# Binarised 3x3 convolution, group normalisation and 7x7 involution, each with residual

A Trainium2 kernel in raw Bass, and a series of changes to it. Each change is traced through the code, then its result is given.

The kernel handles two images at a time on 128 partitions, and each engine runs its own stream; on ScalarE, TensorE and VectorE it has a loop over 15 steps and a final step for the sixteenth pair. The front of a pair takes a mean, signs the input, convolves the signs on TensorE into `Mbank`, adds the scaled result to `xs`, normalises it, and stores fp16 high and low parts in `S`. The back forms `R` through `reduce` and ReLU, transposes patches of `S` into `X`, multiplies them by the tap weights in `Ybank`, scales by `R` into `prod`, sums in `Obank`, gathers into `osb` and adds the result to `xs` for the store. The front of pair p + 1 overlaps the back of pair p. Semaphores with counts that grow over the whole run order every hand-over of a buffer between engines.

## The inputs

The reference program's inputs, by name, type and shape:

~~~text
x: float32 [32, 64, 56, 56]
L0_conv_weight: float32 [64, 64, 3, 3]
L0_conv_scale: float32 [64]
L1_conv_v_reduce: float32 [16, 64]
L1_conv_g_reduce: float32 [16]
L1_conv_b_reduce: float32 [16]
L1_conv_bn_gamma: float32 [16]
L1_conv_bn_beta: float32 [16]
L1_conv_bn_mean: float32 [16]
L1_conv_bn_var: float32 [16]
L1_conv_v_span: float32 [784, 16]
L1_conv_g_span: float32 [784]
L1_conv_b_span: float32 [784]
~~~

## The kernel

This version passes the check below.

~~~python
from contextlib import ExitStack
import concourse.bass as bass
from concourse import mybir
F32 = mybir.dt.float32
F16 = mybir.dt.float16
BF16 = mybir.dt.bfloat16
U32 = mybir.dt.uint32
ALU = mybir.AluOpType
ACT = mybir.ActivationFunctionType
AX = mybir.AxisListType
B, C, H, W = 32, 64, 56, 56
PAIRS = B // 2
HW = H * W
GROUPS, GC = 16, 4
O = 16
K, PAD = 7, 3
TAPS = K * K
PY, PX = 2, 8
POS = PY * PX
IY, IX = PY + K - 1, PX + K - 1
PATCH = IY * IX
STRIPS = W // PX
ROWS = H + 2 * PAD
STRIP = ROWS * IX
Q = 4
JY = H // (PY * Q)
J = JY * STRIPS
UNIT = 2 * J * GC
HALF = J * GC
CR = 8
CHUNKS = H // CR
CW = CR * W
XS, WS = 256.0, 1024.0
EPS = 1e-5
TINY = 1e-30
C_ID, C_SEL = 0, 128
C_G = C_SEL + POS * PATCH
C_E = C_G + 128
C_R = C_E + 56
C_N = C_R + 2 * 64
P_SCALE, P_G, P_B, P_GAMMA, P_BETA, P_MEAN, P_VAR, P_VT = range(8)
P_ROW = P_VT + O
P_CONV = P_ROW + C
P_N = P_CONV + 9 * C
LOADS, ZEROS = 16 * 9, 4
FRONT_M, BACK_M = CHUNKS + 3, JY
T_ALL = 2 * Q * JY
T_ON_DVE = [n % 5 in (0, 2, 4) for n in range(T_ALL)]
CONV_AFTER = {3: (0,), 4: (1,), 5: (2, 3), 6: (4, 5), 7: (6,)}
def build(nc, x, consts, params, span, gb_all, vr_all, out, pairs=PAIRS):
    xv = x.rearrange("(p b) c h w -> p (b c) (h w)", b=2)
    ov = out.rearrange("(p b) c h w -> p (b c) (h w)", b=2)
    steps = pairs - 1
    with ExitStack() as ctx:
        def sb(name, shape, dt=F32):
            return ctx.enter_context(nc.sbuf_tensor(name, shape, dt))
        def sem(name):
            return ctx.enter_context(nc.semaphore(name))
        X = sb("patches", [128, 2 * Q * J * 128], F16)
        wspan = sb("wspan", [128, 2 * GROUPS * PY * 128], F16)
        wbias = sb("wbias", [128, 2 * GROUPS, 48], F16)
        S = sb("strips", [128, 2, STRIPS * STRIP], F16)
        xs = sb("xs", [128, 2 * HW])
        xn = sb("xn", [128, 2, H * IX])
        R = sb("relu", [128, PY, Q, 2, J])
        prod = sb("prod", [128, Q, PY * UNIT])
        osb = sb("osb", [128, J, C])
        ident = sb("ident", [128, 128], F16)
        gmat = sb("gmat", [128, 128])
        esum = sb("esum", [128, 56])
        back = sb("back", [128, 2, 64])
        convw = sb("convw", [128, 9, 128], BF16)
        wred = sb("wred", [128, 2, 240], F16)
        scale = sb("scale", [128, 1])
        red_scale = sb("red_scale", [128, 1])
        red_bias = sb("red_bias", [128, 1])
        alpha = sb("alpha", [128, 1])
        sm = sb("small", [128, 64])
        bn = sb("bn", [128, CHUNKS, 6])
        mv = sb("mv", [128, 2])
        sgn = S[:, 1, 0:(H + 2) * (W + 2)].bitcast(BF16)
        sgn3 = sgn.rearrange("p (h w) -> p h w", w=W + 2)
        Ybank = [ctx.enter_context(nc.psum_tensor(f"ybank{i}", [128, PY, 512], F32)) for i in range(2)]
        Obank = [ctx.enter_context(nc.psum_tensor(f"obank{i}", [128, 512], F32)) for i in range(2)]
        Mbank = [ctx.enter_context(nc.psum_tensor(f"mbank{i}", [128, 512], F32)) for i in range(2)]
        Xv = X[:].rearrange("k (l q j p) -> k l q j p", l=2, q=Q, p=128)
        Wv = wspan[:].rearrange("k (l g d m) -> k l g d m", l=2, g=GROUPS, d=PY)
        setup_loaded = sem("setup_loaded")
        zeroed = sem("zeroed")
        setup_sqrt_in = sem("setup_sqrt_in")
        setup_sqrt_out = sem("setup_sqrt_out")
        convw_ready = sem("convw_ready")
        taps_ready = sem("taps_ready")
        sel_ready = sem("sel_ready")
        sel_read = sem("sel_read")
        chain = sem("chain")
        x_loaded = sem("x_loaded")
        stored = sem("stored")
        sum_ready = sem("sum_ready")
        m_ready = sem("m_ready")
        m_read = sem("m_read")
        nmean_ready = sem("nmean_ready")
        sgn_zeroed = sem("sgn_zeroed")
        sgn_ready = sem("sgn_ready")
        stats_ready = sem("stats_ready")
        var_ready = sem("var_ready")
        std_ready = sem("std_ready")
        affine_ready = sem("affine_ready")
        low_zeroed = sem("low_zeroed")
        high_strip = sem("high_strip")
        low_strip = sem("low_strip")
        r_ready = sem("r_ready")
        r_done = sem("r_done")
        t_ready = sem("t_ready")
        t_act = sem("t_act")
        t_dve = sem("t_dve")
        y_ready = sem("y_ready")
        prod_done = sem("prod_done")
        osum_done = sem("osum_done")
        o_ready = sem("o_ready")
        o_done = sem("o_done")
        out_added = sem("out_added")
        def slot(p):
            return xs[:, bass.ds((p % 2) * HW, HW)]
        def front_use(p, k):
            if isinstance(p, int):
                return k if p == 0 else FRONT_M + (FRONT_M + BACK_M) * (p - 1) + k
            return (p - 1) * (FRONT_M + BACK_M) + FRONT_M + k
        def back_use(p, k, last):
            return p * (FRONT_M + BACK_M) + (FRONT_M if last else 2 * FRONT_M) + k
        def known(eng, value):
            return value if isinstance(value, int) else eng.to_reg(value)
        def tbank(n):
            return Ybank[(n % 4) // 2][:, n % 2, 0:STRIPS * 64].bitcast(F16)
        def tplace(n):
            return n // (Q * JY), n // JY % Q, n % JY
        def strip_range(s):
            return (PAD if s == 0 else 0), (IX - PAD if s == STRIPS - 1 else IX)
        def strip(part, s):
            return S[:, part, s * STRIP + PAD * IX:s * STRIP + (PAD + H) * IX].rearrange("p (h w) -> p h w", w=IX)
        def xn3(s):
            return xn[:, s % 2, :].rearrange("p (h w) -> p h w", w=IX)
        def patch_rows(part, q, jy):
            return Xv[0:PATCH, part, q, STRIPS * jy:STRIPS * (jy + 1), :].rearrange("k j p -> k (j p)")
        DVE_BEFORE = [sum(T_ON_DVE[:n]) for n in range(T_ALL + 1)]
        N_DVE, N_ACT = DVE_BEFORE[T_ALL], T_ALL - DVE_BEFORE[T_ALL]
        tmp = X[:].bitcast(F32)
        t_id, t_sel = tmp[:, 0:128], tmp[0:TAPS, 128:128 + POS * PATCH]
        t_span = tmp[0:TAPS, 2048:2048 + GROUPS * (O + 2)]
        t_gb = tmp[:, 2560:2560 + 2 * TAPS * GROUPS]
        t_vr = tmp[:, 4224:4224 + O * C]
        t_par = tmp[:, 5376:5376 + P_N]
        t_sq = tmp[0:TAPS, 6272:6528]
        t_ss = tmp[0:TAPS, 6528:6544]
        t_rt = tmp[0:TAPS, 6560:6576]
        t_rs = tmp[0:TAPS, 6592:6608]
        t_u = tmp[0:TAPS, 6624:6640]
        t_w = tmp[0:TAPS, 6656:6912]
        t_b = tmp[0:TAPS, 6912:6928]
        t_row = tmp[:, 6944:7008]
        t_vw = tmp[:, 7040:7056]
        t_sel16 = X[0:TAPS, 16384:16384 + POS * PATCH]
        t_w16 = X[0:TAPS, 18432:18432 + 512].rearrange("t (l n) -> t l n", l=2)
        t_b16 = X[0:TAPS, 19200:19232].rearrange("t (l n) -> t l n", l=2)
        def col(i):
            return sm[:, i:i + 1]
        (S_SUM, S_NMEAN, S_GM, S_D, S_T, S_VE, S_SD, S_Y, S_U, S_RS, S_NB) = range(11)
        block = ctx.enter_context(nc.Block())
        @block.sync
        def _(sp):
            for dst, src in ((t_id, consts[:, C_ID:C_ID + 128]), (t_sel, consts[0:TAPS, C_SEL:C_G]),
                             (gmat[:], consts[:, C_G:C_E]), (esum[:], consts[:, C_E:C_R]),
                             (back[:].rearrange("p a b -> p (a b)"), consts[:, C_R:C_N]), (t_span, span),
                             (t_par, params), (t_gb, gb_all.broadcast_to((128, 2 * TAPS * GROUPS))),
                             (t_vr, vr_all.broadcast_to((128, O * C)))):
                sp.dma_start(dst, src).then_inc(setup_loaded, 16)
            sp.dma_start(xs[:, 0:HW], xv[0]).then_inc(x_loaded, 16)
            sp.wait_ge(x_loaded, 16)
            sp.dma_start(xs[:, HW:2 * HW], xv[1]).then_inc(x_loaded, 16)
            def step(p, load_next):
                sp.wait_ge(out_added, p + 1)
                sp.dma_start(ov[p], slot(p)).then_inc(stored, 16)
                sp.wait_ge(stored, 16 * (p + 1))
                if load_next:
                    sp.wait_ge(x_loaded, 16 * (p + 2))
                    sp.dma_start(slot(p), xv[p + 2]).then_inc(x_loaded, 16)
            if pairs > 2:
                with sp.Fori(0, pairs - 2) as p:
                    step(p, True)
            step(pairs - 2, False)
            step(pairs - 1, False)
        @block.gpsimd
        def _(pool):
            pool.memset(S[:].rearrange("p l n -> p (l n)").bitcast(U32), 0).then_inc(zeroed, 1)
            pool.memset(wbias[:].rearrange("p a b -> p (a b)").bitcast(U32), 0).then_inc(zeroed, 1)
            pool.memset(wred[:].rearrange("p a b -> p (a b)").bitcast(U32), 0).then_inc(zeroed, 1)
            pool.memset(convw[:].rearrange("p a b -> p (a b)").bitcast(U32), 0).then_inc(zeroed, 1)
            pool.wait_ge(zeroed, ZEROS)
            def front(p):
                transposed = known(pool, T_ALL * p)
                pool.wait_ge(zeroed, ZEROS)
                pool.wait_ge(t_ready, transposed)
                pool.memset(sgn.bitcast(U32), 0).then_inc(sgn_zeroed, 1)
                convolved = known(pool, front_use(p, CHUNKS) + 1)
                pool.wait_ge(zeroed, ZEROS)
                pool.wait_ge(m_ready, convolved)
                pool.memset(S[:, 1, :].bitcast(U32), 0).then_inc(low_zeroed, 1)
                pool.wait_ge(low_zeroed, p + 1)
                for s in range(STRIPS):
                    lo, hi = strip_range(s)
                    pool.wait_ge(high_strip, STRIPS * p + s + 1)
                    pool.tensor_tensor(strip(1, s)[:, :, lo:hi], xn3(s)[:, :, lo:hi], strip(0, s)[:, :, lo:hi],
                                       ALU.subtract).then_inc(low_strip, 1)
            front(0)
            if steps > 0:
                with pool.Fori(0, steps) as i:
                    front(i + 1)
        @block.scalar
        def _(act):
            act.wait_ge(setup_loaded, LOADS)
            act.wait_ge(zeroed, ZEROS)
            for b in range(2):
                act.activation(convw[64 * b:64 * b + 64, :, 64 * b:64 * b + 64],
                               t_par[64 * b:64 * b + 64, P_CONV:P_N].rearrange("p (t o) -> p t o", t=9),
                               ACT.Sign).then_inc(convw_ready, 1)
            act.wait_ge(setup_sqrt_in, 1)
            act.activation(t_rt, t_ss, ACT.Sqrt).then_inc(setup_sqrt_out, 1)
            act.activation(sm[:, 36:38], sm[:, 34:36], ACT.Sqrt).then_inc(setup_sqrt_out, 1)
            def sign(p):
                turn = known(act, p + 1)
                act.wait_ge(setup_loaded, LOADS)
                act.wait_ge(nmean_ready, turn)
                act.wait_ge(sgn_zeroed, turn)
                act.activation(sgn3[:, 1:H + 1, 1:W + 1], slot(p).rearrange("p (h w) -> p h w", w=W),
                               ACT.Sign, bias=col(S_NMEAN)).then_inc(sgn_ready, 1)
            def root(p):
                act.wait_ge(var_ready, p + 1)
                act.activation(col(S_SD), col(S_VE), ACT.Sqrt).then_inc(std_ready, 1)
            def strips(p):
                act.wait_ge(affine_ready, p + 1)
                act.wait_ge(t_ready, T_ALL * p)
                x3 = slot(p).rearrange("p (h w) -> p h w", w=W)
                for s in range(STRIPS):
                    lo, hi = strip_range(s)
                    src = x3[:, :, PX * s - PAD + lo:PX * s - PAD + hi]
                    read = known(act, STRIPS * p + max(s - 1, 0))
                    act.wait_ge(zeroed, ZEROS)
                    act.wait_ge(low_strip, read)
                    act.activation(xn3(s)[:, :, lo:hi], src, ACT.Identity, bias=col(S_NB), scale=col(S_RS))
                    act.activation(strip(0, s)[:, :, lo:hi], src, ACT.Identity, bias=col(S_NB),
                                   scale=col(S_RS)).then_inc(high_strip, 1)
            def relus(p):
                for dy in range(PY):
                    for b in range(2):
                        act.wait_ge(r_ready, 4 * p + 2 * dy + b + 1)
                        act.activation(R[:, dy, :, b, :],
                                       Ybank[b][:, dy, 0:Q * J].rearrange("m (q j) -> m q j", q=Q),
                                       ACT.Relu, bias=red_bias[:], scale=red_scale[:]).then_inc(r_done, 1)
            def patches(p):
                for n in range(T_ALL):
                    if not T_ON_DVE[n]:
                        part, q, jy = tplace(n)
                        act.wait_ge(t_ready, T_ALL * p + n + 1)
                        act.activation(patch_rows(part, q, jy), tbank(n)[0:PATCH, :], ACT.Copy).then_inc(t_act, 1)
            def gather(p, G):
                act.wait_ge(o_ready, 8 * p + G + 1)
                act.activation(osb[:, :, 2 * GC * G:2 * GC * (G + 1)].rearrange("m j (g c) -> m g j c", g=2),
                               Obank[G % 2][:, 0:2 * HALF].rearrange("m (g j c) -> m g j c", g=2, c=GC),
                               ACT.Copy, scale=alpha[:]).then_inc(o_done, 1)
            sign(0)
            root(0)
            strips(0)
            act.wait_ge(taps_ready, 1)
            relus(0)
            def step(p, more):
                if not isinstance(p, int) or p == 0:
                    act.wait_ge(sel_read, POS + 1)
                patches(p)
                if more:
                    sign(p + 1)
                for G in range(5):
                    gather(p, G)
                if more:
                    root(p + 1)
                    strips(p + 1)
                for G in range(5, 8):
                    gather(p, G)
                if more:
                    relus(p + 1)
            if steps > 0:
                with act.Fori(0, steps) as i:
                    step(i, True)
            step(pairs - 1, False)
        @block.tensor
        def _(pe):
            pe.wait_ge(taps_ready, 1)
            for pos in range(POS):
                if pos >= 4:
                    pe.wait_ge(sel_read, pos - 3)
                pe.matmul(Ybank[(pos % 4) // 2][0:PATCH, pos % 2, :], t_sel16[:, PATCH * pos:PATCH * (pos + 1)],
                          t_w16.rearrange("t l n -> t (l n)"), start=True, stop=True).then_inc(sel_ready, 1)
            for pos in range(POS):
                mm = pe.matmul(Obank[0][0:PATCH, 32 * pos:32 * pos + 32], t_sel16[:, PATCH * pos:PATCH * (pos + 1)],
                               t_b16.rearrange("t l n -> t (l n)"), start=True, stop=True)
            mm.then_inc(sel_ready, 1)
            def m_free(use):
                pe.wait_ge(m_read, use)
            def stat0(p):
                pe.wait_ge(sum_ready, p + 1)
                m_free(front_use(p, 0))
                pe.matmul(Mbank[0][:, 0:1], gmat[:], col(S_SUM), start=True, stop=True).then_inc(m_ready, 1)
            def conv(p, k):
                use = front_use(p, 1 + k)
                if k == 0:
                    pe.wait_ge(convw_ready, 2)
                    pe.wait_ge(sgn_ready, p + 1)
                m_free(use - 1)
                for tap in range(9):
                    dh, dw = tap // 3, tap % 3
                    mm = pe.matmul(Mbank[(1 + k) % 2][:, 0:CW], convw[:, tap, :],
                                   sgn3[:, CR * k + dh:CR * k + dh + CR, dw:dw + W], start=(tap == 0), stop=(tap == 8))
                mm.then_inc(m_ready, 1)
            def stat(p, n):
                pe.wait_ge(stats_ready, 2 * p + n)
                m_free(front_use(p, CHUNKS + n) - 1)
                pe.matmul(Mbank[(CHUNKS + n) % 2][:, 0:1], gmat[:], mv[:, 0:1] if n == 1 else col(S_T),
                          start=True, stop=True).then_inc(m_ready, 1)
            def reduce(p):
                pe.wait_ge(prod_done, 64 * p)
                pe.wait_ge(high_strip, STRIPS * (p + 1))
                pe.wait_ge(low_strip, STRIPS * (p + 1))
                for dy in range(PY):
                    n = 0
                    for dx in range(PX):
                        for wpart, xpart in ((0, 0), (1, 0), (0, 1)):
                            for b in range(2):
                                px = slice(64 * b, 64 * b + 64)
                                base = (PAD + dy) * IX + PAD + dx
                                rhs = S[px, xpart, :].rearrange("c (s r) -> c s r", r=STRIP)[
                                    :, :, base:base + (PY * (Q * JY - 1)) * IX + 1:PY * IX].rearrange(
                                    "c s (j q) -> c q j s", q=Q)
                                mm = pe.matmul(Ybank[b][:, dy, 0:Q * J],
                                               wred[px, wpart, 112 - 16 * dx:240 - 16 * dx], rhs,
                                               start=(n == 0), stop=(n == 3 * PX - 1))
                                if n == 3 * PX - 1:
                                    mm.then_inc(r_ready, 1)
                            n += 1
            def transposes(p):
                pe.wait_ge(r_done, 4 * (p + 1))
                for n in range(T_ALL):
                    part, q, jy = tplace(n)
                    if n >= 4:
                        on_dve = T_ON_DVE[n - 4]
                        before = DVE_BEFORE[n - 3]
                        if on_dve:
                            pe.wait_ge(t_dve, N_DVE * p + before)
                        else:
                            pe.wait_ge(t_act, N_ACT * p + n - 3 - before)
                    first = PY * (Q * jy + q) * IX
                    for s in range(STRIPS):
                        mm = pe.transpose(tbank(n)[0:PATCH, 128 * s:128 * (s + 1)],
                                          S[:, part, s * STRIP + first:s * STRIP + first + PATCH], ident[:])
                    mm.then_inc(t_ready, 1)
                pe.wait_ge(t_dve, N_DVE * (p + 1))
                pe.wait_ge(t_act, N_ACT * (p + 1))
            def taps(p, g, q):
                u = Q * g + q
                if u >= 2:
                    pe.wait_ge(prod_done, 64 * p + u - 1)
                for dy in range(PY):
                    for n, (wpart, xpart) in enumerate(((0, 0), (1, 0), (0, 1))):
                        rhs = Xv[0:PATCH, xpart, q, :, :].rearrange("k j (b c) -> k b j c", b=2)[
                            :, :, :, GC * g:GC * (g + 1)]
                        mm = pe.matmul(Ybank[u % 2][:, dy, 0:UNIT], Wv[0:PATCH, wpart, g, dy, :], rhs,
                                       start=(n == 0), stop=(n == 2))
                mm.then_inc(y_ready, 1)
            def sums(p, g):
                G = g // 2
                cols = slice(HALF * (g % 2), HALF * (g % 2 + 1))
                pe.wait_ge(prod_done, 64 * p + Q * (g + 1))
                if g % 2 == 0:
                    if G >= 1:
                        pe.wait_ge(o_done, 8 * p + G - 1)
                    elif not (isinstance(p, int) and p == 0):
                        pe.wait_ge(o_done, 8 * p)
                for b in range(2):
                    for dy in range(PY):
                        e0 = 24 - 16 * b - 8 * dy
                        for q in range(Q):
                            mm = pe.matmul(Obank[G % 2][32 * q:32 * q + 32, cols], esum[:, e0:e0 + 32],
                                           prod[:, q, UNIT * dy + HALF * b:UNIT * dy + HALF * (b + 1)],
                                           start=(b == 0 and dy == 0), stop=False)
                mm.then_inc(osum_done, 1)
                for b in range(2):
                    for n, (wpart, xpart) in enumerate(((0, 0), (1, 0), (0, 1))):
                        for q in range(Q):
                            mm = pe.matmul(Obank[G % 2][32 * q:32 * q + 32, cols],
                                           wbias[0:PATCH, GROUPS * wpart + g, 16 - 16 * b:48 - 16 * b],
                                           Xv[0:PATCH, xpart, q, :, 64 * b + GC * g:64 * b + GC * (g + 1)],
                                           start=False, stop=(b == 1 and n == 2))
                if g % 2 == 1:
                    mm.then_inc(o_ready, 1)
            def blocks(p, last):
                pe.wait_ge(o_done, 8 * (p + 1))
                for jy in range(JY):
                    use = back_use(p, jy, last)
                    m_free(use - 1 if jy else use)
                    for s in range(STRIPS):
                        for b in range(2):
                            mm = pe.matmul(Mbank[jy % 2][64 * b:64 * b + 64, 64 * s:64 * s + 64],
                                           osb[:, STRIPS * jy + s, :], back[:, b, :], start=True, stop=True)
                    mm.then_inc(m_ready, 1)
            stat0(0)
            for k in range(CHUNKS):
                conv(0, k)
            stat(0, 1)
            stat(0, 2)
            pe.wait_ge(sel_read, POS + 1)
            reduce(0)
            def step(p, more):
                transposes(p)
                for g in range(GROUPS):
                    taps(p, g, 0)
                    taps(p, g, 1)
                    if g >= 1:
                        sums(p, g - 1)
                    taps(p, g, 2)
                    taps(p, g, 3)
                    if more:
                        if g == 1:
                            stat0(p + 1)
                        for k in CONV_AFTER.get(g, ()):
                            conv(p + 1, k)
                        if g == 8:
                            stat(p + 1, 1)
                        if g == 9:
                            stat(p + 1, 2)
                sums(p, GROUPS - 1)
                if more:
                    reduce(p + 1)
                blocks(p, not more)
            if steps > 0:
                with pe.Fori(0, steps) as i:
                    step(i, True)
            step(pairs - 1, False)
        @block.vector
        def _(dve):
            links = [0]
            def link(ins, base=0):
                links[0] += 1
                ins.then_inc(chain, 1)
                dve.wait_ge(chain, base + links[0])
            def inv_root(y, v, root, u, lk):
                lk(dve.reciprocal(y, root))
                lk(dve.tensor_tensor(u, y, y, ALU.mult))
                lk(dve.tensor_tensor(u, u, v, ALU.mult))
                lk(dve.tensor_scalar(u, u, -0.5, 1.5, ALU.mult, ALU.add))
                lk(dve.tensor_tensor(y, y, u, ALU.mult))
            def max_of(dst, src, width):
                link(dve.tensor_reduce(dst, src, AX.X, ALU.max, apply_absolute_value=True))
                link(dve.tensor_scalar(dst, dst, TINY, None, ALU.max))
            def split(high, low, src):
                link(dve.tensor_copy(high, src))
                link(dve.tensor_tensor(low, src, high, ALU.subtract))
            dve.wait_ge(setup_loaded, LOADS)
            dve.wait_ge(zeroed, ZEROS)
            link(dve.tensor_copy(ident[:], t_id))
            link(dve.tensor_copy(t_sel16, t_sel))
            link(dve.tensor_copy(scale[:], t_par[:, P_SCALE:P_SCALE + 1]))
            sv = t_span[:, 0:GROUPS * O]
            link(dve.tensor_tensor(t_sq, sv, sv, ALU.mult))
            link(dve.tensor_reduce(t_ss, t_sq.rearrange("t (g o) -> t g o", o=O), AX.X, ALU.add))
            vrow = t_par[:, P_ROW:P_ROW + C]
            link(dve.tensor_tensor(t_row, vrow, vrow, ALU.mult))
            link(dve.tensor_reduce(sm[:, 34:35], t_row, AX.X, ALU.add))
            dve.tensor_scalar(sm[:, 35:36], t_par[:, P_VAR:P_VAR + 1], EPS, None, ALU.add).then_inc(setup_sqrt_in, 1)
            max_of(col(40), t_gb, 2 * TAPS * GROUPS)
            link(dve.reciprocal(col(41), col(40)))
            link(dve.tensor_scalar(alpha[:], col(40), 1.0 / (XS * WS), None, ALU.mult))
            max_of(col(42), t_vr, O * C)
            link(dve.reciprocal(col(43), col(42)))
            dve.wait_ge(setup_sqrt_out, 2)
            inv_root(t_rs, t_ss, t_rt, t_u, link)
            inv_root(sm[:, 38:40], sm[:, 34:36], sm[:, 36:38], sm[:, 44:46], link)
            gs, bs = t_span[:, GROUPS * O:GROUPS * (O + 1)], t_span[:, GROUPS * (O + 1):GROUPS * (O + 2)]
            link(dve.tensor_scalar(t_u, gs, sm[0:TAPS, 41:42], WS, ALU.mult, ALU.mult))
            link(dve.tensor_tensor(t_u, t_u, t_rs, ALU.mult))
            link(dve.tensor_tensor(t_w.rearrange("t (g o) -> t g o", o=O), sv.rearrange("t (g o) -> t g o", o=O),
                                   t_u.unsqueeze(2).broadcast_to((TAPS, GROUPS, O)), ALU.mult))
            link(dve.tensor_scalar(t_b, bs, sm[0:TAPS, 41:42], WS, ALU.mult, ALU.mult))
            split(t_w16[:, 0, :], t_w16[:, 1, :], t_w)
            split(t_b16[:, 0, :], t_b16[:, 1, :], t_b)
            link(dve.tensor_scalar(t_vw, t_par[:, P_VT:P_VT + O], col(43), WS, ALU.mult, ALU.mult))
            split(wred[:, 0, 112:128], wred[:, 1, 112:128], t_vw)
            def par(i):
                return t_par[:, i:i + 1]
            link(dve.tensor_tensor(col(46), par(P_GAMMA), col(39), ALU.mult))
            link(dve.tensor_tensor(col(47), par(P_G), col(38), ALU.mult))
            link(dve.tensor_tensor(col(47), col(47), col(46), ALU.mult))
            link(dve.tensor_scalar(red_scale[:], col(47), col(42), 1.0 / (XS * WS), ALU.mult, ALU.mult))
            link(dve.tensor_tensor(col(48), par(P_B), par(P_MEAN), ALU.subtract))
            link(dve.tensor_tensor(col(48), col(48), col(46), ALU.mult))
            link(dve.tensor_tensor(red_bias[:], col(48), par(P_BETA), ALU.add))
            dve.tensor_copy(col(49), col(48)).then_inc(taps_ready, 1)
            for pos in range(POS):
                dy, dx = pos // PX, pos % PX
                dve.wait_ge(sel_ready, pos + 1)
                dve.tensor_copy(
                    Wv[0:PATCH, :, :, dy, O * dx:O * (dx + 1)].rearrange("k l g o -> k (l g) o"),
                    Ybank[(pos % 4) // 2][0:PATCH, pos % 2, :].rearrange("k (n o) -> k n o", o=O)).then_inc(sel_read, 1)
            dve.wait_ge(sel_ready, POS + 1)
            dve.tensor_copy(wbias[0:PATCH, :, 16:32],
                            Obank[0][0:PATCH, :].rearrange("k (p n) -> k n p", n=32)).then_inc(sel_read, 1)
            setup_links = links[0]
            front_links = CHUNKS + 13
            def totals(p):
                dve.wait_ge(x_loaded, 16 * (p + 1))
                dve.tensor_reduce(col(S_SUM), slot(p), AX.X, ALU.add).then_inc(sum_ready, 1)
            def negative_mean(p):
                dve.wait_ge(m_ready, front_use(p, 0) + 1)
                dve.tensor_scalar(col(S_NMEAN), Mbank[0][:, 0:1], -1.0 / HW, None, ALU.mult).then_inc(m_read, 1)
                dve.wait_ge(m_read, front_use(p, 0) + 1)
                dve.tensor_copy(col(12), col(S_NMEAN)).then_inc(nmean_ready, 1)
            def chunk(p, k):
                if k == 0:
                    links[0] = 0
                base = setup_links + front_links * p
                rows = xs[:, bass.ds((p % 2) * HW + CW * k, CW)]
                dve.wait_ge(m_ready, front_use(p, 1 + k) + 1)
                dve.scalar_tensor_tensor(rows, Mbank[(1 + k) % 2][:, 0:CW], scale[:], rows, ALU.mult,
                                         ALU.add).then_inc(m_read, 1)
                written = known(dve, front_use(p, 1 + k) + 1)
                dve.wait_ge(setup_loaded, LOADS)
                dve.wait_ge(m_read, written)
                dve.bn_stats(bn[:, k, :], rows).then_inc(chain, 1)
                links[0] += 1
                counted = known(dve, base + links[0])
                dve.wait_ge(setup_loaded, LOADS)
                dve.wait_ge(chain, counted)
                if k == CHUNKS - 1:
                    dve.bn_aggr(mv[:], bn[:].rearrange("p a b -> p (a b)")).then_inc(stats_ready, 1)
            def spread(p):
                base = setup_links + front_links * p
                dve.wait_ge(m_ready, front_use(p, CHUNKS + 1) + 1)
                link(dve.tensor_copy(col(S_GM), Mbank[(CHUNKS + 1) % 2][:, 0:1]), base)
                link(dve.tensor_tensor(col(S_D), mv[:, 0:1], col(S_GM), ALU.subtract), base)
                link(dve.tensor_tensor(col(S_U), col(S_D), col(S_D), ALU.mult), base)
                dve.tensor_tensor(col(S_T), col(S_U), mv[:, 1:2], ALU.add).then_inc(stats_ready, 1)
                dve.wait_ge(stats_ready, 2 * (p + 1))
                link(dve.tensor_copy(col(13), col(S_T)), base)
                dve.tensor_copy(col(14), col(13)).then_inc(m_read, 1)
            def variance(p):
                base = setup_links + front_links * p
                dve.wait_ge(m_ready, front_use(p, CHUNKS + 2) + 1)
                link(dve.tensor_scalar(col(S_VE), Mbank[(CHUNKS + 2) % 2][:, 0:1], EPS, None, ALU.add), base)
                dve.tensor_copy(col(15), col(S_VE)).then_inc(var_ready, 1)
            def affine(p):
                base = setup_links + front_links * p
                dve.wait_ge(std_ready, p + 1)
                inv_root(col(S_Y), col(S_VE), col(S_SD), col(S_U), lambda ins: link(ins, base))
                link(dve.tensor_scalar(col(S_RS), col(S_Y), XS, None, ALU.mult), base)
                link(dve.tensor_tensor(col(16), col(S_GM), col(S_RS), ALU.mult), base)
                link(dve.tensor_scalar(col(S_NB), col(16), -1.0, None, ALU.mult), base)
                dve.tensor_copy(col(17), col(S_NB)).then_inc(affine_ready, 1)
                dve.tensor_copy(col(18), col(S_NB)).then_inc(m_read, 1)
                assert links[0] == front_links, links[0]
            def patches(p):
                for n in range(T_ALL):
                    if T_ON_DVE[n]:
                        part, q, jy = tplace(n)
                        dve.wait_ge(t_ready, T_ALL * p + n + 1)
                        dve.tensor_copy(patch_rows(part, q, jy).bitcast(U32),
                                        tbank(n)[0:PATCH, :].bitcast(U32)).then_inc(t_dve, 1)
            def product(p, g, q):
                u = Q * g + q
                dve.wait_ge(y_ready, 64 * p + u + 1)
                if q == 0:
                    if u == 0:
                        dve.wait_ge(r_done, 4 * (p + 1))
                    dve.wait_ge(osum_done, GROUPS * p + g)
                dve.tensor_tensor(
                    prod[:, q, :].rearrange("m (d n c) -> m d n c", d=PY, c=GC),
                    Ybank[u % 2][:, :, 0:UNIT].rearrange("m d (n c) -> m d n c", c=GC),
                    R[:, :, q, :, :].rearrange("m d b j -> m d (b j)").unsqueeze(3).broadcast_to((128, PY, 2 * J, GC)),
                    ALU.mult).then_inc(prod_done, 1)
            def outputs(p, last):
                for jy in range(JY):
                    use = back_use(p, jy, last)
                    rows = xs[:, bass.ds((p % 2) * HW + CW * jy, CW)].rearrange(
                        "p (y s x) -> p s y x", y=8, s=STRIPS)
                    dve.wait_ge(m_ready, use + 1)
                    dve.tensor_tensor(rows, Mbank[jy % 2][:, 0:CW].rearrange("p (s y x) -> p s y x", s=STRIPS, y=8),
                                      rows, ALU.add).then_inc(m_read, 1)
                dve.wait_ge(m_read, back_use(p, JY - 1, last) + 1)
                dve.tensor_copy(col(19), col(S_NB)).then_inc(out_added, 1)
            totals(0)
            negative_mean(0)
            for k in range(CHUNKS):
                chunk(0, k)
            spread(0)
            variance(0)
            affine(0)
            def step(p, more):
                patches(p)
                for g in range(GROUPS):
                    for q in range(Q):
                        product(p, g, q)
                        if more:
                            if (g, q) == (0, 3):
                                totals(p + 1)
                            if (g, q) == (2, 0):
                                negative_mean(p + 1)
                            if q == 1:
                                for k in CONV_AFTER.get(g - 1, ()):
                                    chunk(p + 1, k)
                            if (g, q) == (9, 1):
                                spread(p + 1)
                            if (g, q) == (10, 1):
                                variance(p + 1)
                            if (g, q) == (10, 3):
                                affine(p + 1)
                outputs(p, not more)
            if steps > 0:
                with dve.Fori(0, steps) as i:
                    step(i, True)
            step(pairs - 1, False)
def constants():
    import numpy as np
    c = np.zeros((128, C_N), np.float32)
    c[:, C_ID:C_ID + 128] = np.eye(128)
    for dy in range(PY):
        for dx in range(PX):
            for ky in range(K):
                for kx in range(K):
                    c[ky * K + kx, C_SEL + (dy * PX + dx) * PATCH + (dy + ky) * IX + dx + kx] = 1
    for m in range(128):
        c[m, C_G + m // 2 * 2:C_G + m // 2 * 2 + 2] = 0.5
        c[m, C_E + 24 + m // O] = 1
    for q in range(Q):
        for b in range(2):
            for dy in range(PY):
                for dx in range(PX):
                    c[32 * q + 16 * b + PX * dy + dx, C_R + 64 * b + 8 * (PY * q + dy) + dx] = 1
    return c
def layouts(w, scale, v_reduce, per_o, v_span, g_span, b_span):
    import numpy as np
    p = np.zeros((128, P_N), np.float32)
    p[:, P_SCALE] = np.tile(scale, 2)
    for i, v in enumerate(per_o):
        p[:, P_G + i] = np.tile(v, PX)
    p[:, P_VT:P_VT + O] = np.tile(v_reduce.T, (2, 1))
    p[:, P_ROW:P_ROW + C] = np.tile(v_reduce, (PX, 1))
    p[:, P_CONV:P_N] = np.tile(w.transpose(1, 2, 3, 0).reshape(C, 9 * C), (2, 1))
    span = np.concatenate([v_span.reshape(TAPS, GROUPS * O), g_span.reshape(TAPS, GROUPS),
                           b_span.reshape(TAPS, GROUPS)], axis=1)
    gb = np.concatenate([g_span, b_span]).reshape(1, -1)
    return p, np.ascontiguousarray(span), gb, np.ascontiguousarray(v_reduce.reshape(1, -1))
def program(arrays, pairs=PAIRS):
    import concourse.bacc as bacc
    nc = bacc.Bacc("TRN2", target_bir_lowering=False, num_devices=1)
    ins = [nc.dram_tensor(n, a.shape, mybir.dt.from_np(a.dtype), kind="ExternalInput").ap() for n, a in arrays.items()]
    out = nc.dram_tensor("out_dram", (2 * pairs, C, H, W), F32, kind="ExternalOutput").ap()
    build(nc, *ins, out, pairs=pairs)
    return nc
def inputs_of(x, L0_conv_weight, L0_conv_scale, L1_conv_v_reduce, L1_conv_g_reduce, L1_conv_b_reduce,
              L1_conv_bn_gamma, L1_conv_bn_beta, L1_conv_bn_mean, L1_conv_bn_var, L1_conv_v_span,
              L1_conv_g_span, L1_conv_b_span):
    import numpy as np
    per_o = [np.asarray(a) for a in (L1_conv_g_reduce, L1_conv_b_reduce, L1_conv_bn_gamma, L1_conv_bn_beta,
                                     L1_conv_bn_mean, L1_conv_bn_var)]
    p, span, gb, vr = layouts(np.asarray(L0_conv_weight), np.asarray(L0_conv_scale), np.asarray(L1_conv_v_reduce),
                              per_o, np.asarray(L1_conv_v_span), np.asarray(L1_conv_g_span),
                              np.asarray(L1_conv_b_span))
    return {"x_dram": np.ascontiguousarray(x), "consts_dram": constants(), "params_dram": p, "span_dram": span,
            "gb_dram": gb, "vr_dram": vr}
def kernel(**inputs):
    from concourse.bass_utils import run_bass_kernel_spmd
    arrays = inputs_of(**inputs)
    nc = program(arrays)
    r = run_bass_kernel_spmd(nc, [arrays], core_ids=[0])
    return r.results[0]["out_dram"]
~~~

## The check

Each version is built for the chip and then run in the instruction-level simulator with its race detector on. The run must end, and the outputs must be finite and agree with the reference within bounds. A version can fail by a data race (a PSUM bank conflict among them), a semaphore race, a deadlock, NaN or inf, wrong values, a read of memory that it has not written, or a refusal by the build. The simulator fills memory that was never written with NaN and refuses most reads of bytes that still belong to an earlier tile.

## Change 1, to the kernel above

~~~diff
--- before.py
+++ after.py
@@ -226,6 +226,8 @@
             act.wait_ge(setup_sqrt_in, 1)
             act.activation(t_rt, t_ss, ACT.Sqrt).then_inc(setup_sqrt_out, 1)
             act.activation(sm[:, 36:38], sm[:, 34:36], ACT.Sqrt).then_inc(setup_sqrt_out, 1)
+            act.wait_ge(setup_sqrt_out, 2)
+            act.activation(sm[:, 50:51], sm[:, 36:37], ACT.Copy).then_inc(o_done, 1)
             def sign(p):
                 turn = known(act, p + 1)
                 act.wait_ge(setup_loaded, LOADS)
@@ -238,14 +240,16 @@
                 act.activation(col(S_SD), col(S_VE), ACT.Sqrt).then_inc(std_ready, 1)
             def strips(p):
                 act.wait_ge(affine_ready, p + 1)
-                act.wait_ge(t_ready, T_ALL * p)
+                if not (isinstance(p, int) and p == 0):
+                    act.wait_ge(t_ready, T_ALL * p)
                 x3 = slot(p).rearrange("p (h w) -> p h w", w=W)
                 for s in range(STRIPS):
                     lo, hi = strip_range(s)
                     src = x3[:, :, PX * s - PAD + lo:PX * s - PAD + hi]
                     read = known(act, STRIPS * p + max(s - 1, 0))
                     act.wait_ge(zeroed, ZEROS)
-                    act.wait_ge(low_strip, read)
+                    if not (isinstance(read, int) and read == 0):
+                        act.wait_ge(low_strip, read)
                     act.activation(xn3(s)[:, :, lo:hi], src, ACT.Identity, bias=col(S_NB), scale=col(S_RS))
                     act.activation(strip(0, s)[:, :, lo:hi], src, ACT.Identity, bias=col(S_NB),
                                    scale=col(S_RS)).then_inc(high_strip, 1)
@@ -302,9 +306,12 @@
             for pos in range(POS):
                 mm = pe.matmul(Obank[0][0:PATCH, 32 * pos:32 * pos + 32], t_sel16[:, PATCH * pos:PATCH * (pos + 1)],
                                t_b16.rearrange("t l n -> t (l n)"), start=True, stop=True)
+                if pos == 0:
+                    mm.then_inc(osum_done, 1)
             mm.then_inc(sel_ready, 1)
             def m_free(use):
-                pe.wait_ge(m_read, use)
+                if not (isinstance(use, int) and use == 0):
+                    pe.wait_ge(m_read, use)
             def stat0(p):
                 pe.wait_ge(sum_ready, p + 1)
                 m_free(front_use(p, 0))
@@ -326,7 +333,8 @@
                 pe.matmul(Mbank[(CHUNKS + n) % 2][:, 0:1], gmat[:], mv[:, 0:1] if n == 1 else col(S_T),
                           start=True, stop=True).then_inc(m_ready, 1)
             def reduce(p):
-                pe.wait_ge(prod_done, 64 * p)
+                if not (isinstance(p, int) and p == 0):
+                    pe.wait_ge(prod_done, 64 * p)
                 pe.wait_ge(high_strip, STRIPS * (p + 1))
                 pe.wait_ge(low_strip, STRIPS * (p + 1))
                 for dy in range(PY):
@@ -379,10 +387,7 @@
                 cols = slice(HALF * (g % 2), HALF * (g % 2 + 1))
                 pe.wait_ge(prod_done, 64 * p + Q * (g + 1))
                 if g % 2 == 0:
-                    if G >= 1:
-                        pe.wait_ge(o_done, 8 * p + G - 1)
-                    elif not (isinstance(p, int) and p == 0):
-                        pe.wait_ge(o_done, 8 * p)
+                    pe.wait_ge(o_done, 8 * p + max(G, 1))
                 for b in range(2):
                     for dy in range(PY):
                         e0 = 24 - 16 * b - 8 * dy
@@ -401,7 +406,7 @@
                 if g % 2 == 1:
                     mm.then_inc(o_ready, 1)
             def blocks(p, last):
-                pe.wait_ge(o_done, 8 * (p + 1))
+                pe.wait_ge(o_done, 8 * (p + 1) + 1)
                 for jy in range(JY):
                     use = back_use(p, jy, last)
                     m_free(use - 1 if jy else use)
@@ -577,7 +582,7 @@
                 if q == 0:
                     if u == 0:
                         dve.wait_ge(r_done, 4 * (p + 1))
-                    dve.wait_ge(osum_done, GROUPS * p + g)
+                    dve.wait_ge(osum_done, GROUPS * p + g + 1)
                 dve.tensor_tensor(
                     prod[:, q, :].rearrange("m (d n c) -> m d n c", d=PY, c=GC),
                     Ybank[u % 2][:, :, 0:UNIT].rearrange("m d (n c) -> m d n c", c=GC),
~~~

The change adds one setup increment each to `o_done` and `osum_done`, raises by one the counts that `sums`, `blocks` and `product` derive from them, and skips several waits whose integer target is zero. Two things are to be checked: whether every wait on `o_done` and `osum_done` still stands for the same gathers and sums, and whether each skipped wait guards no earlier access.

`o_done` receives one increment from the setup copy, which follows `setup_sqrt_out` of 2 and writes column 50, used nowhere else. A count of `8 * p + max(G, 1)` then stands for 8p gathers when `G` is 0 or 1, and for 8p + G - 1 above that, which includes gather `G - 2`, the last reader of `Obank[G % 2]`. `blocks` awaits one setup increment plus 8(p + 1) gathers. `osum_done` gains one from the matmul at `pos == 0`, so `GROUPS * p + g + 1` still means 16p + g sums. The Trainium skill's PSUM page gives ScalarE a strict FIFO queue and matmuls completion in program order, so each count names the earliest ones.

Every skipped target is 0. In `strips(0)` no transpose has read `S`, and `s` 0 and 1 are the first writers of the two `xn` halves. `m_free(0)` belongs to `stat0(0)` and `conv(0, 0)`, the first users of the two `Mbank` tensors. `reduce(0)` precedes every product. Loop values of `p` are not integers, so those waits remain.

Verdict: it passes the check.

Result: the version passed the check.

## Change 2, on top of change 1

This one passes the check and is taken as given; a later change starts from it.

~~~diff
--- before.py
+++ after.py
@@ -199,7 +199,8 @@
             def front(p):
                 transposed = known(pool, T_ALL * p)
                 pool.wait_ge(zeroed, ZEROS)
-                pool.wait_ge(t_ready, transposed)
+                if not (isinstance(p, int) and p == 0):
+                    pool.wait_ge(t_ready, transposed)
                 pool.memset(sgn.bitcast(U32), 0).then_inc(sgn_zeroed, 1)
                 convolved = known(pool, front_use(p, CHUNKS) + 1)
                 pool.wait_ge(zeroed, ZEROS)
~~~

## Change 3, on top of change 2

~~~diff
--- before.py
+++ after.py
@@ -407,7 +407,7 @@
                 if g % 2 == 1:
                     mm.then_inc(o_ready, 1)
             def blocks(p, last):
-                pe.wait_ge(o_done, 8 * (p + 1) + 1)
+                pe.wait_ge(o_done, 8 * (p + 1))
                 for jy in range(JY):
                     use = back_use(p, jy, last)
                     m_free(use - 1 if jy else use)
~~~

The change lowers the `o_done` count that `blocks` awaits from `8 * (p + 1) + 1` to `8 * (p + 1)`. Two things are to be checked: whether that count, with the setup increment of `o_done` included, implies that all eight `gather` writes to `osb` have finished, and whether the `o_done` waits in `sums` still order each reuse of `Obank` after its `gather`.

`o_done` holds one setup increment and then one per `gather`, eight per pair. For `p` 0 the target `8 * (p + 1)` is 8, reached by the setup copy and gathers 0 to 6. Gather 7 writes `osb[:, :, 56:64]`, while the first matmul of `blocks` takes `osb[:, STRIPS * jy + s, :]`, all 64 columns at `jy` 0 and `s` 0.

Another path would have to cover gather 7. `reduce(p + 1)` waits for `high_strip`, but ScalarE runs `strips(p + 1)` after gather 4 and before gather 5. `m_free` waits for `m_read`, whose last front increment VectorE makes after `std_ready`, but `root(p + 1)` also stands between gathers 4 and 5. The read of `osb` is therefore unordered with the write of its last eight columns, a shortfall of one that recurs for each pair.

In `sums` the target is `8 * p + max(G, 1)`. Less the setup increment it means 8p gathers for `G` 0 and 1, and 8p + G - 1 above, so the last gather from `Obank[G % 2]` precedes each reuse of it. That place holds; the race is on `osb`.

Verdict: it fails with a data race.

Result: the version failed with a data race.

~~~text
RaceCondition: Single-core race (core 0)
READ(osb) without proper synchronization with prior op WRITE(osb) which is Activation instruction #71, but this READ is only synchronized with Activation instructions through #70.
Prior Instruction I-467 : ACT Activation wait:S[o_ready]>=R[Activation_tmp_464] out=[dt.float32@osb_set+56:[[3136, 128], [4, 2], [64, 49], [1, 4]]] in=[dt.float32@obank1_set:[[512, 128], [1, 392]], 0, dt.float32@alpha_set:[[1, 128], [1, 1]], 0] func=ActivationFunctionType.Copy  update:S[o_done]++1
Current Instruction I-2813 :  PE Matmult wait:S[m_read]>=R[PE_tmp_2810] out=[dt.float32@mbank0_set:[[512, 64], [1, 64]]] in=[dt.float32@back_set:[[128, 128], [1, 64]], dt.float32@osb_set:[[3136, 128], [1, 64]]] start_tensor_calc=True stop_tensor_calc=True tile_size=(128, 64) tile_position=(0, 0) 
~~~

## Change 4, to the kernel above

~~~diff
--- before.py
+++ after.py
@@ -302,9 +302,12 @@
             for pos in range(POS):
                 mm = pe.matmul(Obank[0][0:PATCH, 32 * pos:32 * pos + 32], t_sel16[:, PATCH * pos:PATCH * (pos + 1)],
                                t_b16.rearrange("t l n -> t (l n)"), start=True, stop=True)
+                if pos == 0:
+                    mm.then_inc(osum_done, 1)
             mm.then_inc(sel_ready, 1)
             def m_free(use):
-                pe.wait_ge(m_read, use)
+                if not (isinstance(use, int) and use == 0):
+                    pe.wait_ge(m_read, use)
             def stat0(p):
                 pe.wait_ge(sum_ready, p + 1)
                 m_free(front_use(p, 0))
~~~

The change lets the first bias matmul of the setup increment `osum_done` and makes `m_free` skip its wait when `use` is the integer 0. Two things are to be checked: whether `Mbank` has no earlier user where `m_free` now skips, and whether the `osum_done` count awaited in `product` implies that `sums` has finished reading the `prod` slots about to be overwritten.

`m_free` receives the integer 0 twice: from `stat0(0)`, where `front_use(0, 0)` is 0, and from `conv(0, 0)`, where the use is 1 and 1 is subtracted. These are the first writers of `Mbank[0]` and `Mbank[1]`, and of PSUM the setup uses only `Ybank` and `Obank`, so no reader is passed over. All later uses give larger integers or loop values and keep their waits.

`osum_done` now holds 1 before any call of `sums`. `product` awaits `GROUPS * p + g` when `q` is 0. For pair 0 and group 1 the target is 1, meant to be `sums(0, 0)`, but the setup matmul already meets it.

The other wait of that product is `y_ready` of 5, which stands for `taps(0, 1, 0)`. On TensorE `taps(0, 1, 1)`, with six matmuls, and then `sums(0, 0)` come after that point. VectorE can therefore overwrite `prod[:, 0, :]` with group 1 while the first `esum` matmul of `sums(0, 0)` has yet to read group 0 from it. The write and the read are unordered.

Verdict: it fails with a data race.

Result: the version failed with a data race.

~~~text
RaceCondition: Single-core race (core 0)
WRITE(prod) without proper synchronization with prior op READ(prod) which is PE instruction #623, but this WRITE is only synchronized with PE instructions through #616.
Prior Instruction I-1398 :  PE Matmult wait:S[o_done]>=R[PE_tmp_1395] out=[dt.float32@obank0_set:[[512, 32], [1, 196]]] in=[dt.float32@prod_set:[[3136, 128], [1, 196]], dt.float32@esum_set+24:[[56, 128], [1, 32]]] start_tensor_calc=True stop_tensor_calc=False tile_size=(128, 32) tile_position=(0, 0) 
Current Instruction I-4998 : DVE TensorTensor wait:S[osum_done]>=R[DVE_tmp_4995] out=[dt.float32@prod_set:[[3136, 128], [1, 784]]] in=[dt.float32@ybank0_set:[[1024, 128], [512, 2], [1, 392]], dt.float32@relu_set:[[784, 128], [392, 2], [1, 98], [0, 4]]] op=AluOpType.mult  update:S[prod_done]++1
~~~
